# A change to a kernel

A Trainium2 kernel in Tile for eight cores. Each change is traced through the code before it is run; then its result is given, and at the end why.

## The inputs

From the reference program:

~~~python
kernel_name = 'mk_conv_preact_d2_conv_nchw192_122339'
~~~

The reference program's inputs, by name, type and shape, before any split over the cores:

~~~text
x: bfloat16 [2, 192, 64, 64]
L0_conv_w_qkv: bfloat16 [576, 192]
L0_conv_b_qkv: bfloat16 [576]
L0_conv_w_dw: bfloat16 [576, 1, 3, 3]
L0_conv_b_dw: bfloat16 [576]
L0_conv_w_proj: bfloat16 [192, 192]
L0_conv_b_proj: bfloat16 [192]
L0_conv_temperature: bfloat16 [4, 1, 1]
L1_conv_ln_w: bfloat16 [192]
L1_conv_ln_b: bfloat16 [192]
L1_conv_Wq: bfloat16 [192, 192]
L1_conv_Wk: bfloat16 [192, 192]
L1_conv_Wv: bfloat16 [192, 192]
L1_conv_w1: bfloat16 [1]
L1_conv_w2: bfloat16 [1]
~~~

## The kernel

This version passes the check below. Parts that the changes do not touch are left out, as marked.

~~~python
import numpy as np
import ml_dtypes
import concourse.bass as bass
import concourse.tile as tile
from concourse import mybir
F32 = mybir.dt.float32
BF = mybir.dt.bfloat16
AF = mybir.ActivationFunctionType
ALU = mybir.AluOpType
PSUM = bass.MemoryType.PSUM
ET = mybir.EngineType
C = 192
HD = 48
N = 4096
HC = 96
QC = 1024
EPS = 1e-5
def input_shard_spec():
    return {
        "x": ("core_a", None, None, None),
        "L0_conv_temperature": (("core_b", "hbm"), None, None),
    }
# ... lines 23 to 39 left out
def kernel(tc, ins, outs):
    nc = tc.nc
    V, A, T, G, S = nc.vector, nc.scalar, nc.tensor, nc.gpsimd, nc.sync
# ... lines 43 to 49 left out
    with (
        tc.tile_pool(name="sb", bufs=1) as sb,
# ... lines 52 to 54 left out
    ):
        psc = tc.tile_pool(name="ps", bufs=1, space=PSUM)
        ps = psc.__enter__()
        def mt(name):
            return ps.tile([128, 512], F32, tag="m", name=name, bufs=2)
        def at_(name):
            return ps.tile([128, 512], F32, tag="acc", name=name, bufs=2)
        def st(name):
            return ps.tile([128, 2, 512], F32, tag="S", name=name, bufs=2)
        def mm(out, lhsT, rhs, start=True, stop=True, **kw):
            T.matmul(out, lhsT, rhs, start=start, stop=stop, **kw)
        xs = sb.tile([HC, 2, N], BF, name="xs")
# ... lines 67 to 70 left out
        cb = sb.tile([128, 548], BF, name="cb")
        A.dma_start(out=cb[:], in_=cb_d[:])
        I128 = cb[:, 0:128]
        E64 = cb[:, 128:192]
        M2 = cb[0:112, 192:194]
        DUP = cb[0:48, 194:322]
        wq_sb = sb.tile([HD, 3, C], BF, name="wq_sb")
        for t in range(3):
            A.dma_start(out=wq_sb[:, t, :], in_=inp["L0_conv_w_qkv"][bass.ds(hidx * HD + t * C, HD), :])
        prm = sb.tile([HD, 27], BF, name="prm")
# ... lines 81 to 83 left out
        b24 = sb.tile([24, 128], BF, name="b24")
        G.memset(b24[:], 0.0)
        G.dma_start(out=b24[0:12, 0:48], in_=inp["L0_conv_b_qkv"].rearrange("(r p) -> r p", p=48))
        G.dma_start(out=b24[12:24, 0:48], in_=inp["L0_conv_b_dw"].rearrange("(r p) -> r p", p=48))
        tempb = sb.tile([128, 1], BF, name="tempb")
        A.dma_start(out=tempb[:], in_=inp["L0_conv_temperature"].rearrange("a b c -> (a b c)").partition_broadcast(128))
        wp_sb = sb.tile([HC, 2, C], BF, name="wp_sb")
        S.dma_start(out=wp_sb[:], in_=inp["L0_conv_w_proj"].rearrange("(a p) c -> p a c", a=2))
        bp_sb = sb.tile([HC, 2], BF, name="bp_sb")
        S.dma_start(out=bp_sb[:], in_=inp["L0_conv_b_proj"].rearrange("(a p) -> p a", a=2))
        bdv_sb = sb.tile([HD, 4], BF, name="bdv_sb")
        S.dma_start(out=bdv_sb[:], in_=inp["L0_conv_b_dw"][2 * C:3 * C].rearrange("(h p) -> p h", h=4))
        w1_sb = sb.tile([HC, 3, 2, C], BF, name="w1_sb")
        for i, nme in enumerate(("Wq", "Wk", "Wv")):
            S.dma_start(out=w1_sb[:, i], in_=inp["L1_conv_" + nme].rearrange("(a p) c -> p a c", a=2))
        lnb_row = sb.tile([HC, 2, C], BF, name="lnb_row")
        S.dma_start(out=lnb_row[:, 0, :], in_=inp["L1_conv_ln_w"].partition_broadcast(HC))
        S.dma_start(out=lnb_row[:, 1, :], in_=inp["L1_conv_ln_b"].partition_broadcast(HC))
        lnb_col = sb.tile([HC, 2], BF, name="lnb_col")
        S.dma_start(out=lnb_col[:], in_=inp["L1_conv_ln_b"].rearrange("(a p) -> p a", a=2))
        w12 = sb.tile([128, 2], BF, name="w12")
        S.dma_start(out=w12[:, 0:1], in_=inp["L1_conv_w1"].partition_broadcast(128))
        S.dma_start(out=w12[:, 1:2], in_=inp["L1_conv_w2"].partition_broadcast(128))
        l0c = tc.tile_pool(name="l0", bufs=1)
        l0 = l0c.__enter__()
        l0rc = tc.tile_pool(name="l0r", bufs=2)
        l0r = l0rc.__enter__()
        qkp = l0.tile([128, 66, 66], BF, name="qkp")
        vC = l0.tile([112, 66, 64], BF, name="vC")
        vA = l0.tile([112, 66, 64], BF, name="vA")
        vsb = l0.tile([128, 32, 64], BF, name="vsb")
        qd = l0.tile([128, 4, 2, 512], BF, name="qd")
        kh = l0.tile([128, 4, 512], BF, name="kh")
        warm = l0.tile([128, 512], BF, name="warm")
        V.memset(warm[:], 0.0)
        WTr = sb.tile([HC, 2, 256], BF, name="WTr")
        V.memset(WTr[:], 0.0)
        dgv = sb.tile([112, 6, HD], BF, name="dgv")
# ... lines 122 to 132 left out
        G.memset(vA[64:112, :, 63:64], 0.0)
        def warmup(k, name):
            p = st(name)
            for i in range(k):
                mm(p[:, i % 2, :], warm[:, 0:128], warm[:])
        st0 = sb.tile([HC, 12, 6], F32, name="st0")
        sA = sb.tile([HC, 2, 2], F32, name="sA")
        junk = l0.tile([HC, 1024], BF, name="junk")
        cf = sb.tile([128, 224], F32, name="cf")
        G.tensor_copy(cf[:], cb[:, 322:546])
        D2 = cf[:, 96:98]
        G6 = sb.tile([HC, 3, 96], F32, name="G6")
        for k, f in enumerate((1.0 / 6.0, 0.5 / 6.0, 1.0 / (6.0 * N))):
            G.tensor_scalar(G6[:, k, :], cf[0:96, 0:96], f, 1.0, ALU.mult, ALU.mult)
        cmask = sb.tile([128, 1], F32, name="cmask")
        G.tensor_copy(cmask[:], cb[:, 546:547])
        def bnA(q):
            V.bn_stats(st0[:, q, :], xs[:, 0, q * 512:(q + 1) * 512])
        def actA(q):
            sl = slice(q * 1024, (q + 1) * 1024)
            A.activation(junk[:], xs[:, 1, sl], AF.Identity, accum_out=sA[:, 0, q - 2:q - 1])
            A.activation(junk[:], xs[:, 1, sl], AF.Square, accum_out=sA[:, 1, q - 2:q - 1])
# ... lines 155 to 171 left out
        pp = mt("pprm")
        mm(pp[:, 0:27], DUP, prm[:])
        mm(pp[:, 32:56], b24[:], I128[0:24, 0:24])
        prmd = sb.tile([128, 33], F32, name="prmd")
# ... lines 176 to 180 left out
        dg = sb.tile([128, 9, 64], BF, name="dg")
# ... lines 182 to 189 left out
        absT = sb.tile([128, 1], F32, name="absT")
        tempf = sb.tile([128, 1], F32, name="tempf")
        V.tensor_copy(tempf[:], tempb[:])
        V.scalar_tensor_tensor(absT[:], tempf[:], -1.0, tempf[:], ALU.mult, ALU.max)
        biasq = sb.tile([128, 1], F32, name="biasq")
        biask = sb.tile([128, 1], F32, name="biask")
# ... lines 196 to 200 left out
        def group_fin(p, name):
            g = sb.tile([HC, 2, 2], F32, name=name + "_g")
            V.tensor_copy(g[:].rearrange("p a s -> p (a s)"), p[0:96, 0:4])
            var = sb.tile([HC, 2], F32, name=name + "_v")
            V.tensor_tensor(var[:], g[:, :, 0], g[:, :, 0], ALU.mult)
            V.tensor_tensor(var[:], g[:, :, 1], var[:], ALU.subtract)
            V.tensor_scalar(var[:], var[:], 0.0, EPS, ALU.max, ALU.add)
            A.activation(var[:], var[:], AF.Ln)
            r = sb.tile([HC, 2], F32, name=name + "_r")
            A.activation(r[:], var[:], AF.Exp, scale=-0.5)
            return g[:, :, 0], r
        mv = sb.tile([HC, 2, 2], F32, name="mv")
        mq = sb.tile([HC, 2], F32, name="mq")
# ... lines 214 to 217 left out
        pg = mt("pg0")
# ... lines 219 to 224 left out
        WTs = sb.tile([HC, 2, 256], BF, name="WTs")
        V.tensor_scalar(WTs[:, 0, :], WTr[:, 0, :], r0[:, 0:1], None, ALU.mult)
        A.activation(WTs[:, 1, :], WTr[:, 1, :], AF.Identity, scale=r0[:, 1:2])
        mhl = sb.tile([HC, 2, 2], BF, name="mhl")
# ... lines 229 to 233 left out
        biasqk = sb.tile([128, 1], F32, name="biasqk")
# ... lines 235 to 240 left out
        biasv = sb.tile([128, 1], F32, name="biasv")
        V.tensor_tensor(biasv[:], prmd[:, 29:30], pbv[:, 0:1], ALU.subtract)
        V.tensor_tensor(biasv[:], biasv[:], pbv[:, 1:2], ALU.subtract)
        def pre_qk(c, p=None):
            p = mt(f"pqk{c}")[:] if p is None else p
            for a in range(2):
                mm(p, WTs[:, a, 0:128], xs[:, a, c * 512:(c + 1) * 512], start=(a == 0), stop=(a == 1))
            V.tensor_scalar(qkp[:, 1 + 8 * c:9 + 8 * c, 1:65], p.rearrange("p (r w) -> p r w", r=8), biasqk[:], None, ALU.add)
        def pre_v(c, p=None):
            p = mt(f"pv{c}")[:] if p is None else p
            for a in range(2):
                mm(p, WTs[:, a, 128:256], xs[:, a, c * 512:(c + 1) * 512], start=(a == 0), stop=(a == 1))
            r0_, r1_ = 1 + 8 * c, 9 + 8 * c
            if c < 5:
                A.activation(vC[0:64, r0_:r1_, :], p[0:64, :].rearrange("p (r w) -> p r w", r=8), AF.Identity, bias=biasv[0:64])
            else:
                V.tensor_scalar(vC[0:64, r0_:r1_, :], p[0:64, :].rearrange("p (r w) -> p r w", r=8), biasv[0:64], None, ALU.add)
            G.tensor_copy(vC[64:112, r0_ - 1:r1_ - 1, :], vC[0:48, r0_:r1_, :])
            G.tensor_copy(vA[0:64, r0_:r1_, 1:64], vC[0:64, r0_:r1_, 0:63])
            G.tensor_copy(vA[64:112, r0_:r1_, 0:63], vC[0:48, r0_:r1_, 1:64])
        dws = {}
        def dw_taps(i, ks):
            if 0 in ks:
                dws[i] = (mt(f"dq{i}"), mt(f"dk{i}"))
            pq, pk = dws[i]
            for k in ks:
                dy, dx = k // 3, k % 3
                for c in range(2):
                    r = (2 * i + c) * 8 + dy
                    for (pp_, p0) in ((pq, 0), (pk, 64)):
                        mm(pp_[64 * c:64 * c + 64, :], dg[p0:p0 + 48, k, :], qkp[p0:p0 + 48, r:r + 8, dx:dx + 64],
                           start=(k == 0), stop=(k == 8))
        def dw_ev(i):
            pq, pk = dws.pop(i)
            qr = l0r.tile([128, 512], BF, name="qr")
            kr = l0r.tile([128, 512], BF, name="kr")
            if i == 0:
                A.activation(kr[:], pk[:], AF.Identity, bias=biask[:])
            V.tensor_scalar(qr[:], pq[:], biasq[:], None, ALU.add)
            if i > 0:
                V.tensor_scalar(kr[:], pk[:], biask[:], None, ALU.add)
            sq = l0r.tile([128, 2, 512], BF, name="sq")
            V.tensor_tensor(sq[:, 0, :], qr[:], qr[:], ALU.mult)
            V.tensor_tensor(sq[:, 1, :], kr[:], kr[:], ALU.mult)
            dws[i] = (qr, kr, sq)
        def dw_norm(i):
            qr, kr, sq = dws[i]
            pn = mt(f"pn{i}")
            for w in range(2):
                for t in range(4):
                    o = w * 8 + t * 2
                    mm(pn[:, o:o + 2], sq[0:112, w, t * 128:(t + 1) * 128], M2)
            rn = l0r.tile([128, 16], F32, name="rn")
            V.tensor_scalar(rn[:], pn[:, 0:16], 1e-24, None, ALU.max)
            dws[i] = (qr, kr, rn)
        def dw_rn(i):
            qr, kr, rn = dws[i]
            A.activation(rn[:], rn[:], AF.Ln, scale=float(2 ** 24))
            A.activation(rn[:], rn[:], AF.Exp, scale=-0.5)
            V.tensor_scalar(rn[:, 0:8], rn[:, 0:8], float(2 ** 12), None, ALU.mult)
            V.tensor_scalar(rn[:, 8:16], rn[:, 8:16], float(2 ** 12), tempf[:], ALU.mult, ALU.mult)
            R = l0r.tile([128, 16, 64], BF, name="R")
            V.tensor_copy(R[:, 8:16], rn[:, 8:16].unsqueeze(2).to_broadcast([128, 8, 64]))
            V.memset(R[:, 8:16, 48:49], 1.0)
            G.tensor_copy(R[:, 0:8], rn[:, 0:8].unsqueeze(2).to_broadcast([128, 8, 64]))
            G.memset(R[:, 0:8, 48:49], 1.0)
            dws[i] = (qr, kr, R)
        def dw_scale(i):
            qr, kr, R = dws.pop(i)
            for w, raw in ((1, kr), (0, qr)):
                pbc = mt(f"pbc{i}_{w}")
                for t in range(4):
                    o = w * 8 + t * 2
                    mm(pbc[:, t * 128:(t + 1) * 128], R[:, o:o + 2, :].rearrange("p a b -> p (a b)"), I128)
                if w == 0:
                    V.tensor_tensor(qd[:, i, 0, :], raw[:], pbc[:], ALU.mult)
                    V.tensor_copy(qd[0:64, i, 1, :], qd[64:128, i, 0, :])
                    V.tensor_copy(qd[64:128, i, 1, :], qd[0:64, i, 0, :])
                else:
                    V.tensor_tensor(kh[:, i, :], raw[:], pbc[:], ALU.mult)
        def dw_v(i, half):
            if half == 0:
                dws["v", i] = mt(f"dv{i}")
            pv = dws["v", i]
            for t in range(4 * half, 4 * half + 4):
                r = (8 * i + t) * 2
                for k, (src, dr) in enumerate(((vC, 0), (vC, 2), (vA, 0), (vA, 1), (vA, 2))):
                    mm(pv[:, t * 48:(t + 1) * 48], src[:, r + dr:r + dr + 2, :], dgv[:, k, :], start=(k == 0), stop=(k == 4))
            if half == 1:
                dws.pop(("v", i))
                V.tensor_copy(vsb[:, 8 * i:8 * i + 8, 0:48], pv[:, 0:384].rearrange("p (t c) -> p t c", t=8))
        acc_of, s_of, e_of = {}, {}, {}
        def avlag(n):
            vi = SEQ[n][0]
            m = n - VFIRST[vi]
            if vi == 0:
                return 2
            return {0: 5, 1: 4, 2: 4, 3: 3, 4: 3}.get(m, 2)
        def emitS(n):
            vi, g, i, t, par = SEQ[n]
            s = st(f"s{n}")
            s_of[n] = s
            for c in range(2):
                for r in range(2):
                    mm(s[64 * c:64 * c + 64, r, :],
                       kh[64 * r:64 * r + 49, i, t * 128 + 64 * c:t * 128 + 64 * c + 64],
                       qd[64 * r:64 * r + 49, g, par, :])
        def emitE(n):
            s = s_of.pop(n)
            e = l0r.tile([128, 1024], BF, name="e", bufs=7)
            e_of[n] = e
            sf = s[:].rearrange("p a b -> p (a b)")
            A.activation(e[:], sf, AF.Exp)
# ... lines 354 to 366 left out
        WpT = sb.tile([128, 4, C], BF, name="WpT")
        bpp = sb.tile([HC, 2], F32, name="bpp")
        Xcm = sb.tile([97, 2, N], BF, name="Xcm")
        xsq = sb.tile([HC, 2, N], BF, name="xsq")
        Xtm = sb.tile([128, 32, 194], BF, name="Xtm")
        G.memset(Xtm[:, :, 96:97], 1.0)
        G.memset(Xtm[:, :, 193:194], 1.0)
        gram = sb.tile([HC, 2, 97], F32, name="gram")
        def prep_proj(a):
            for hh in range(2):
                p = mt(f"wpt{a}{hh}")
                for h2 in range(2):
                    h = hh * 2 + h2
                    for r in (0, 64):
                        mm(p[r:r + 48, h2 * 96:h2 * 96 + 96], wp_sb[:, a, h * 48:(h + 1) * 48], I128[0:96, 0:96])
                for r in (0, 64):
                    V.tensor_copy(WpT[r:r + 48, 2 * hh:2 * hh + 2, a * HC:(a + 1) * HC], p[r:r + 48, 0:192].rearrange("p (h c) -> p h c", h=2))
        def prep_projb():
            p = mt("pbp")
            for a in range(2):
                for h in range(4):
                    mm(p[0:96, a:a + 1], WpT[0:48, h, a * HC:(a + 1) * HC], bdv_sb[:, h:h + 1], start=(h == 0), stop=(h == 3))
            V.tensor_tensor(bpp[:], p[0:96, 0:2], bp_sb[:], ALU.add)
        fin = {}
        s2g = [l0.tile([128, 512], F32, name=f"s2_{g}") for g in range(4)]
        seen = set()
        def fin_acc(vi):
            g = VIS[vi][0]
            acc = acc_of.pop(vi)
            if g in seen:
                V.tensor_tensor(s2g[g][:], s2g[g][:], acc[0][:], ALU.add)
            else:
                V.tensor_copy(s2g[g][:], acc[0][:])
            seen.add(g)
            V.tensor_tensor(s2g[g][:], s2g[g][:], acc[1][:], ALU.add)
        def fin_den(g):
            s2 = s2g[g]
            pd = mt(f"pd{g}")
            for t in range(4):
                mm(pd[:, 2 * t:2 * t + 2], s2[:, t * 128:(t + 1) * 128], D2)
            rd = l0r.tile([128, 8], F32, name="rd")
            V.reciprocal(rd[:], pd[:, 0:8])
            Rd = l0r.tile([128, 8, 64], BF, name="Rd")
            V.tensor_copy(Rd[:], rd[:].unsqueeze(2).to_broadcast([128, 8, 64]))
            fin[g] = Rd
        def fin_send(g):
            s2, Rd = s2g[g], fin[g]
            pr_ = mt(f"prd{g}")
            for t in range(4):
                mm(pr_[:, t * 128:(t + 1) * 128], Rd[:, 2 * t:2 * t + 2, :].rearrange("p a b -> p (a b)"), I128)
            at = l0r.tile([128, 512], BF, name="at")
            V.tensor_tensor(at[:], s2[:], pr_[:], ALU.mult)
            ag = l0r.tile([128, 8, 512], BF, name="ag")
            with tc.collective(replica_groups=[list(range(8))], shared_outs=[ag[:]], sems=1) as cc:
                (recv,) = cc.sems
                inc = cc.remote_dma_broadcast_einops(ag[:], at[:], remote_sem=recv, repeat="R p f -> S p R f")
                cc.wait_inc(recv, inc, acquire=[ag[:]])
            fin[g] = ag
        def fin_my(g):
            ag = fin[g]
            my = l0r.tile([128, 4, 512], BF, name="my")
            if g < 3:
                G.tensor_copy(my[:], ag[:, bass.ds(bidx * 4, 4), :])
            else:
                V.tensor_copy(my[:, 0:1], ag[:, bass.ds(bidx * 4, 1), :])
                A.copy(my[:, 3:4], ag[:, bass.ds(bidx * 4 + 3, 1), :])
                V.tensor_copy(my[:, 1:3], ag[:, bass.ds(bidx * 4 + 1, 2), :])
            fin[g] = my
        def fin_proj(g, a):
            my = fin[g]
            mk = at_ if g == 3 and a == 1 else mt
            p = [mk(f"pp{g}{a}{c}")[:] for c in range(2)]
            for h in range(4):
                for c in range(2):
                    mm(p[c][0:96, :], WpT[64 * c:64 * c + 48, h, a * HC:(a + 1) * HC],
                       my[64 * c:64 * c + 48, h, :],
                       start=(h == 0), stop=(h == 3 and not (g == 3 and c == 1)))
            for c in range(2):
                ch = 2 * g + c
                sl = slice(ch * 512, (ch + 1) * 512)
                if g == 3 and c == 1:
                    mm(p[c][0:96, :], I128[0:96, 0:96], xs[:, a, sl], start=False, stop=True)
                    A.activation(Xcm[0:96, a, sl], p[c][0:96, :], AF.Identity, bias=bpp[:, a:a + 1])
                    A.activation(xsq[:, a, sl], Xcm[0:96, a, sl], AF.Square)
                else:
                    V.scalar_tensor_tensor(Xcm[0:96, a, sl], p[c][0:96, :], bpp[:, a:a + 1], xs[:, a, sl], ALU.add, ALU.add)
                    G.tensor_tensor(xsq[:, a, sl], Xcm[0:96, a, sl], Xcm[0:96, a, sl], ALU.mult)
        def fin_tr(g, k):
            p = mt(f"px{g}{k}")
            j0 = g * 8 + 2 * k
            for t in range(2):
                j = j0 + t
                for a in range(2):
                    mm(p[:, t * 192 + a * 96:t * 192 + a * 96 + 96], Xcm[0:96, a, j * 128:(j + 1) * 128], I128[0:96, 0:96])
            o = Xtm[:, j0:j0 + 2, :].rearrange("p t (a c) -> p (t a) c", a=2)[:, :, 0:96]
            i_ = p[:, 0:384].rearrange("p (ta c) -> p ta c", ta=4)
            if g == 3 and k % 2 == 1:
                A.copy(o, i_)
            else:
                V.tensor_copy(o, i_)
        def fin_gram(g):
            p = mt(f"gr{g}")
            for j in range(g * 8, g * 8 + 8):
                mm(p[0:96, 0:97], Xtm[:, j, 0:96], Xtm[:, j, 0:97], start=(j == g * 8), stop=False, skip_group_check=True)
                mm(p[0:96, 97:194], Xtm[:, j, 97:193], Xtm[:, j, 97:194], start=False, stop=(j == g * 8 + 7), skip_group_check=True)
            pv_ = p[0:96, 0:194].rearrange("p (a c) -> p a c", a=2)
            if g == 3:
                gram_sums(pv_, e1s)
            elif g == 0:
                V.tensor_copy(gram[:], pv_)
            else:
                V.tensor_tensor(gram[:], gram[:], pv_, ALU.add)
        e1p = sb.tile([HC, 2, 2], F32, name="e1p")
        e1s = sb.tile([HC, 2, 2], F32, name="e1s")
        def gram_sums(src, dst):
            gtmp = sb.tile([HC, 2, 96], F32, name="gtmp" + ("p" if dst is e1p else "s"))
            V.tensor_tensor(gtmp[:], src[:, :, 0:96], I128[0:96, 0:96].unsqueeze(1).to_broadcast([96, 2, 96]), ALU.mult)
            V.tensor_copy(dst[:, :, 0:1], src[:, :, 96:97])
            V.reduce_sum(dst[:, :, 1], gtmp[:], axis=mybir.AxisListType.X)
        def stat_prev():
            gram_sums(gram[:], e1p)
        Wc = sb.tile([HC, 3, 2, C], BF, name="Wc")
        M1T = sb.tile([HC, 2, 2, 97], BF, name="M1T")
        M1Z = sb.tile([HC, 2, C], BF, name="M1Z")
        WvT = sb.tile([HC, 2, C], BF, name="WvT")
        qb = sb.tile([HC, 2, 2], F32, name="qb")
        qbb = sb.tile([HC, 2, 2], BF, name="qbb")
        czq = sb.tile([97, 2], F32, name="czq")
        czb = sb.tile([HC, 2], BF, name="czb")
        WvTh = sb.tile([97, 2, C], BF, name="WvTh")
        ab = sb.tile([128, 2], F32, name="ab")
        tmpw = sb.tile([HC, 2, C], F32, name="tmpw")
        def prep_ab():
            e12 = sb.tile([128, 2], F32, name="e12")
            mx = sb.tile([128, 1], F32, name="mx")
            V.tensor_tensor(mx[:], w12[:, 0:1], w12[:, 1:2], ALU.max)
            V.tensor_scalar(e12[:], w12[:], mx[:], None, ALU.subtract)
            A.activation(e12[:], e12[:], AF.Exp)
            V.tensor_tensor(mx[:], e12[:, 0:1], e12[:, 1:2], ALU.add)
            V.reciprocal(mx[:], mx[:])
            V.tensor_scalar(ab[:], e12[:], mx[:], None, ALU.mult)
        sm = sb.tile([HC, 2], F32, name="sm")
        def prep_w(i):
            V.tensor_tensor(tmpw[:], w1_sb[:, i], lnb_row[:, 0:1, :].to_broadcast([HC, 2, C]), ALU.mult)
            V.reduce_sum(sm[:], tmpw[:], axis=mybir.AxisListType.X)
            V.tensor_scalar(sm[:], sm[:], 1.0 / C, None, ALU.mult)
            V.tensor_tensor(Wc[:, i], tmpw[:], sm[:].unsqueeze(2).to_broadcast([HC, 2, C]), ALU.subtract)
            if i < 2:
                V.tensor_tensor(tmpw[:], w1_sb[:, i], lnb_row[:, 1:2, :].to_broadcast([HC, 2, C]), ALU.mult)
                V.reduce_sum(qb[:, i, :], tmpw[:], axis=mybir.AxisListType.X)
                V.tensor_copy(qbb[:, i, :], qb[:, i, :])
        def prep_m():
            for (dst, l, r_) in (("T", 0, 1), ("Z", 1, 0)):
                p = mt("pm" + dst)
                for cc_ in range(2):
                    for d in range(2):
                        mm(p[0:96, cc_ * 192:(cc_ + 1) * 192], Wc[:, l, d, cc_ * HC:(cc_ + 1) * HC], Wc[:, r_, d, :], start=(d == 0), stop=(d == 1))
                if dst == "T":
                    V.tensor_copy(M1T[:].rearrange("p a b c -> p (a b) c")[:, :, 0:96], p[0:96, 0:384].rearrange("p (k c) -> p k c", k=4))
                else:
                    V.tensor_copy(M1Z[:].rearrange("p a c -> p (a c)"), p[0:96, 0:384])
# ... lines 528 to 542 left out
        def prep_v():
# ... lines 544 to 548 left out
            wvT = sb.tile([HC, 2, C], BF, name="wvT")
# ... lines 550 to 568 left out
        dw_v(0, 1)
        pre_qk(4, at_("pqa4")[:])
        pre_v(4, at_("pva4")[:])
        dw_scale(0)
        prep_ab()
        VIS = [(0, (0, 1)), (1, (0, 1)), (0, (2,)), (1, (2,)), (2, (0, 1, 2)), (0, (3,)), (1, (3,)), (2, (3,)), (3, (0, 1, 2, 3))]
        SEQ, VFIRST, VLAST = [], {}, {}
        for vi, (g, bl) in enumerate(VIS):
# ... lines 577 to 582 left out
        bg = {}
        def at_step(n, *fs):
            bg.setdefault(n, []).extend(fs)
        at_step(0, lambda: dw_taps(1, range(0, 4)))
        at_step(1, lambda: dw_taps(1, range(4, 9)), lambda: dw_ev(1))
        at_step(3, lambda: dw_v(1, 0))
        at_step(4, lambda: dw_norm(1), lambda: dw_v(1, 1))
        at_step(5, lambda: dw_rn(1), lambda: dw_scale(1))
        for (b, i) in ((8, 2), (32, 3)):
            at_step(b + 0, lambda i=i: pre_qk(2 * i + 1))
            at_step(b + 1, lambda i=i: pre_v(2 * i + 1))
            if i < 3:
                at_step(b + 2, lambda i=i: pre_qk(2 * i + 2))
                at_step(b + 3, lambda i=i: pre_v(2 * i + 2))
            o = b + 5
            for q in range(3):
                at_step(o + q, lambda i=i, q=q: dw_taps(i, range(3 * q, 3 * q + 3)))
            at_step(o + 2, lambda i=i: dw_ev(i))
            at_step(o + 6, lambda i=i: dw_norm(i))
            at_step(o + 7, lambda i=i: dw_v(i, 0))
            at_step(o + 8, lambda i=i: dw_rn(i), lambda i=i: dw_v(i, 1))
            at_step(o + 11, lambda i=i: dw_scale(i))
        at_step(48, lambda: G.memset(Xcm[96:97, 0, :], 1.0), lambda: prep_proj(0))
        at_step(50, lambda: prep_proj(1))
        at_step(52, prep_projb)
        for vi in range(8):
            at_step(VLAST[vi] + 2, lambda vi=vi: fin_acc(vi))
        for g, vi in ((0, 5), (1, 6), (2, 7)):
            b = VLAST[vi] + 1
            at_step(b + 4, lambda g=g: fin_den(g))
            at_step(b + 6, lambda g=g: fin_send(g))
            at_step(b + 12, lambda g=g: fin_my(g))
            at_step(b + 15, lambda g=g: fin_proj(g, 0))
            at_step(b + 17, lambda g=g: fin_proj(g, 1))
            for k in range(4):
                at_step(b + 19 + k, lambda g=g, k=k: fin_tr(g, k))
            at_step(b + 25, lambda g=g: fin_gram(g))
        at_step(126, lambda: stat_prev())
        for k, f in zip((50, 52, 54, 57, 59, 61), (lambda: prep_w(0), lambda: prep_w(1), lambda: prep_w(2), prep_m, prep_s, prep_v)):
            at_step(k, f)
        NS = 128
# ... lines 624 to 643 left out
        fin_my(3)
        fin_proj(3, 0)
        fin_proj(3, 1)
        for k in range(4):
            fin_tr(3, k)
        fin_gram(3)
        l0rc.__exit__(None, None, None)
        l0c.__exit__(None, None, None)
        psc.__exit__(None, None, None)
        l1c = tc.tile_pool(name="l1", bufs=1)
        l1 = l1c.__enter__()
        l1rc = tc.tile_pool(name="l1r", bufs=2)
        l1r = l1rc.__enter__()
        psc = tc.tile_pool(name="ps1", bufs=1, space=PSUM)
        ps1 = psc.__enter__()
        def tt_(name):
            return ps1.tile([128, 512], F32, tag="t", name=name, bufs=4)
        def ut_(name):
            return ps1.tile([128, 512], F32, tag="u", name=name, bufs=4)
        pg = tt_("pg1")
        mm(pg[0:96, 0:4], G6[:, 2, :], e1p[:].rearrange("p a s -> p (a s)"), start=True, stop=False)
        mm(pg[0:96, 0:4], G6[:, 2, :], e1s[:].rearrange("p a s -> p (a s)"), start=False, stop=True)
        m1, r1 = group_fin(pg, "g1")
        rm = sb.tile([HC, 2], F32, name="rm")
        V.tensor_tensor(rm[:], r1[:], m1, ALU.mult)
        Xg = l1.tile([HC, 2, QC], BF, name="Xg")
        def make_xg(n):
            for a in range(2):
                V.tensor_scalar(Xg[:, a, n * 512:(n + 1) * 512], Xcm[0:96, a, bass.ds(hidx * QC + n * 512, 512)],
                                r1[:, a:a + 1], rm[:, a:a + 1], ALU.mult, ALU.subtract)
        wst = sb.tile([HC, 2, 2], BF, name="wst")
        wsq = sb.tile([HC, 2, 2], BF, name="wsq")
        r2 = sb.tile([HC, 3, 2], F32, name="r2")
        cst = sb.tile([HC, 2, 2], F32, name="cst")
        rmh = sb.tile([HC, 2, 2], BF, name="rmh")
        onesf = sb.tile([HC, 128], F32, name="onesf")
# ... lines 680 to 694 left out
        cbc = sb.tile([128, 2], F32, name="cbc")
        A.copy(cbc[:], pc[:, 0:2])
        def tok_mm(p, k, sl):
            for a in range(2):
                mm(p[:, 2 * k:2 * k + 2], Xcm[0:96, a, sl], wst[:, a, :], start=(a == 0), stop=False)
            for a in range(2):
                mm(p[:, 2 * k:2 * k + 2], xsq[:, a, sl], wsq[:, a, :], start=False, stop=(a == 1))
        def tok_var(p, k, name):
            mu = sb.tile([128, k], F32, name=name + "_mu")
            e2 = sb.tile([128, k], F32, name=name + "_e2")
            pv_ = p[:, 0:2 * k].rearrange("p (j s) -> p j s", s=2)
            V.tensor_scalar(mu[:], pv_[:, :, 0], cbc[:, 0:1], None, ALU.add)
            V.tensor_scalar(e2[:], pv_[:, :, 1], cbc[:, 1:2], None, ALU.add)
            V.tensor_tensor(mu[:], mu[:], mu[:], ALU.mult)
            V.tensor_tensor(e2[:], e2[:], mu[:], ALU.subtract)
            V.tensor_scalar(e2[:], e2[:], 0.0, EPS, ALU.max, ALU.add)
            A.activation(e2[:], e2[:], AF.Ln)
            return e2
        Qa = l1.tile([97, 2, QC], BF, name="Qa")
        zst = {}
        def own_stats(n):
            p = tt_(f"pown{n}")
            for t in range(4):
                tok_mm(p, t, bass.ds(hidx * QC + n * 512 + t * 128, 128))
            lnq = tok_var(p, 4, f"own{n}")
            rq = sb.tile([128, 4], F32, name=f"rq{n}")
            A.activation(rq[:], lnq[:], AF.Exp, scale=-0.5)
            Rq = l1r.tile([128, 4, 97], BF, name="Rq")
            V.tensor_copy(Rq[:], rq[:].unsqueeze(2).to_broadcast([128, 4, 97]))
            zst[n] = Rq
        def zmm(n, jc):
            p = ut_(f"pq{n}{jc}") if n == 0 else tt_(f"pq{n}{jc}")
            for a in range(2):
                mm(p[0:97, :], M1T[:, a, jc, :], Xg[:, a, n * 512:(n + 1) * 512], start=(a == 0), stop=(a == 1))
            return p
        def rbc_of(n):
            Rq = zst.pop(n)
            p = tt_(f"pbq{n}")
            for t in range(4):
                mm(p[0:97, t * 128:(t + 1) * 128], Rq[:, t, :], I128)
            rbc = l1r.tile([97, 512], F32, name="rbc")
            A.copy(rbc[:], p[0:97, :])
            return rbc
        def qa_fin(n, jc, p, rbc):
            qt_ = l1r.tile([97, 512], F32, name="qt_")
            V.tensor_tensor(qt_[:], p[0:97, :], rbc[:], ALU.mult)
            A.activation(Qa[:, jc, n * 512:(n + 1) * 512], qt_[:], AF.Identity, scale=rcol[:, jc:jc + 1], bias=czr[:, jc:jc + 1])
        own_stats(0)
        pwz = ut_("pwz")
        for cc_ in range(2):
            k = 0
            for z in range(2):
                for hl in range(2):
                    mm(pwz[0:96, cc_:cc_ + 1], M1Z[:, z, cc_ * HC:(cc_ + 1) * HC], rmh[:, z, hl:hl + 1], start=(k == 0), stop=(k == 3))
                    k += 1
        A.copy(M1T[:, :, 0, 96], pwz[0:96, 0:2])
        k = 0
        for z in range(2):
            for hl in range(2):
                mm(pwz[96:97, 8:9], rmh[:, z, hl:hl + 1], czb[:, z:z + 1], start=(k == 0), stop=(k == 3), tile_position=(0, 96), skip_group_check=True)
                k += 1
        A.copy(czq[96:97, 0:1], pwz[96:97, 8:9])
        zp = [None, zmm(0, 1)]
        zp[0] = zmm(0, 0)
        rcol = sb.tile([97, 2], F32, name="rcol")
        G.memset(rcol[:], 1.0)
        G.tensor_copy(rcol[0:96, :], r1[:])
        czr = sb.tile([97, 2], F32, name="czr")
        G.tensor_tensor(czr[:], czq[:], rcol[:], ALU.mult)
        rstd = sb.tile([128, 32], F32, name="rstd")
        rstd15 = sb.tile([128, 32], F32, name="rstd15")
        nlr = sb.tile([128, 32], F32, name="nlr")
        stdb = sb.tile([128, 32], BF, name="stdb")
        def key_mm(j0, j1):
            p = tt_(f"ptk{j0}")
            for j in range(j0, j1):
                tok_mm(p, j - j0, slice(j * 128, (j + 1) * 128))
            return p
        def key_stats(p, j0, j1):
            lv = tok_var(p, j1 - j0, f"key{j0}")
            A.activation(stdb[:, j0:j1], lv[:], AF.Exp, scale=0.5)
            A.activation(rstd[:, j0:j1], lv[:], AF.Exp, scale=-0.5)
            A.activation(rstd15[:, j0:j1], lv[:], AF.Exp, scale=-0.75)
            V.tensor_scalar(nlr[:, j0:j1], lv[:], -0.5, None, ALU.mult)
            V.tensor_copy(Xtm[:, j0:j1, 193], stdb[:, j0:j1])
        pk0 = key_mm(0, 8)
        rbc = rbc_of(0)
        key_stats(pk0, 0, 8)
        qa_fin(0, 1, zp[1], rbc)
        pk1 = key_mm(8, 32)
        for hf in range(2):
            p = ut_(f"pst{hf}")
            for t in range(4):
                mm(p[96:97, t * 128:(t + 1) * 128], stdb[:, hf * 4 + t:hf * 4 + t + 1], I128, tile_position=(0, 96))
            (V.tensor_copy if hf == 0 else A.copy)(Xcm[96:97, 1, hf * 512:(hf + 1) * 512], p[96:97, :])
        qa_fin(0, 0, zp[0], rbc)
        key_stats(pk1, 8, 32)
        pt = ut_("pstd")
        mm(pt[0:24, 0:128], stdb[:, 8:32], I128)
        stdT = sb.tile([24, 128], BF, name="stdT")
        V.tensor_copy(stdT[:], pt[0:24, 0:128])
        S.dma_start(out=Xcm[96:97, 1, 1024:4096].rearrange("o (j t) -> o j t", j=24), in_=stdT[:])
        r1p = sb.tile([HC, 2], F32, name="r1p")
        base = l1.tile([HC, 2, QC], F32, name="base")
        def late_a():
            make_xg(1)
            own_stats(1)
        def late_b():
            rbc = rbc_of(1)
            for jc in range(2):
                qa_fin(1, jc, zmm(1, jc), rbc)
        def late_c():
            for a in range(2):
                V.tensor_scalar(WvTh[0:96, a, :], WvT[:, a, :], r1[:, a:a + 1], None, ALU.mult)
            pr = tt_("pr")
            k = 0
            for a in range(2):
                for hl in range(2):
                    mm(pr[96:97, 0:192], rmh[:, a, hl:hl + 1], WvT[:, a, :], start=(k == 0), stop=(k == 3), tile_position=(0, 96))
                    k += 1
            V.tensor_copy(WvTh[96:97, 0, :], pr[96:97, 0:192])
        def late_d():
            V.tensor_scalar(r1p[:], r1[:], 1.0, None, ALU.add)
            for a in range(2):
                V.tensor_scalar(base[:, a, :], Xcm[0:96, a, bass.ds(hidx * QC, QC)], r1p[:, a:a + 1], rm[:, a:a + 1], ALU.mult, ALU.subtract)
        s1, e1, racc = {}, {}, {}
        CH = [(0, 512), (512, 384), (896, 128)]
        STEPS = [(n, jj) for n in range(len(CH)) for jj in range(16)]
        def S1(k):
            n, jj = STEPS[k]
            q0, w = CH[n]
            s1[k] = []
            for b in range(2):
                j = jj * 2 + b
                s = tt_(f"t{n}_{j}")
                for a in range(2):
                    mm(s[:, 0:w], Xcm[0:97, a, j * 128:(j + 1) * 128], Qa[:, a, q0:q0 + w], start=(a == 0), stop=(a == 1))
                s1[k].append(s)
        def E1(k):
# ... lines 834 to 836 left out
            e = l1r.tile([128, 2, 512], BF, name="e1", bufs=3)
            rr = l1r.tile([128, 2, 512], BF, name="rr", bufs=3)
            r2t = l1r.tile([128, 2, 512], BF, name="r2t", bufs=3)
            def ex(b):
                j = jj * 2 + b
                A.activation(e[:, b, 0:w], s[b][:, 0:w], AF.Exp, bias=nlr[:, j:j + 1], scale=rstd[:, j:j + 1])
            def re(b):
                j = jj * 2 + b
                V.tensor_scalar(rr[:, b, 0:w], s[b][:, 0:w], rstd15[:, j:j + 1], 0.0, ALU.mult, ALU.max)
# ... lines 846 to 866 left out
        def U1(n):
            q0, w = CH[n]
            acc = racc.pop(n)
            U = l1r.tile([128, 4, 194], BF, name="U")
            cn = l1r.tile([128, 4], F32, name="cn")
            tmp = l1r.tile([128, 4, 194], F32, name="utmp")
            for qt in range(w // 128):
                A.activation(tmp[:, qt, :], acc[qt][:, 194:388], AF.Identity, scale=ab[:, 1:2])
                V.reciprocal(cn[:, qt:qt + 1], acc[qt][:, 193:194])
                V.tensor_scalar(cn[:, qt:qt + 1], cn[:, qt:qt + 1], ab[:, 0:1], None, ALU.mult)
                V.scalar_tensor_tensor(U[:, qt, :], acc[qt][:, 0:194], cn[:, qt:qt + 1], tmp[:, qt, :], ALU.mult, ALU.add)
            outq[n] = U
        def O1(n):
            q0, w = CH[n]
            last = n == len(CH) - 1
            U = outq.pop(n)
            UT = l1r.tile([97, 2, 512], BF, name="UT")
# ... lines 884 to 888 left out
            ot = l1r.tile([HC, 2, w], BF, name=f"ot{n}", bufs=1)
# ... lines 890 to 894 left out
            og = l1r.tile([HC, 8, 2 * w], BF, name=f"og{n}", bufs=1)
# ... lines 896 to 900 left out
            for b in range(2):
                for a in range(2):
                    eng = A if last and a == 1 else S
                    eng.dma_start(out=ov[b, a, :, :, q0:q0 + w], in_=og[:, 4 * b:4 * b + 4, a * w:(a + 1) * w])
        late = {4: late_a, 7: late_b, 9: late_c, 11: late_d}
# ... lines 906 to 926 left out
~~~

## The check

Each version is built for the chip and then run in the instruction-level simulator with its race detector on. The run must end, and the outputs must be finite and agree with the reference within bounds. A version can fail by a data race, a semaphore race, a deadlock, NaN or inf, wrong values, a read of memory that it has not written, or a refusal by the build. The simulator fills memory that was never written with NaN and refuses most reads of bytes that still belong to an earlier tile. Tile gives a tile its slot at its first write; tiles of one tag take their slots in the order in which the code first writes them, while other ready work may be reordered; a deadlock over slots is found when the kernel is built.

## Change 1, to the kernel above

~~~diff
--- before.py
+++ after.py
@@ -140,9 +140,9 @@
         junk = l0.tile([HC, 1024], BF, name="junk")
         cf = sb.tile([128, 224], F32, name="cf")
         G.tensor_copy(cf[:], cb[:, 322:546])
-        D2 = cf[:, 96:98]
-        G6 = sb.tile([HC, 3, 96], F32, name="G6")
-        for k, f in enumerate((1.0 / 6.0, 0.5 / 6.0, 1.0 / (6.0 * N))):
+        D2 = cb[:, 418:420]
+        G6 = sb.tile([HC, 4, 96], F32, name="G6")
+        for k, f in enumerate((1.0 / 6.0, 0.5 / 6.0, 1.0 / (6.0 * N), 512.0 / (6.0 * N))):
             G.tensor_scalar(G6[:, k, :], cf[0:96, 0:96], f, 1.0, ALU.mult, ALU.mult)
         cmask = sb.tile([128, 1], F32, name="cmask")
         G.tensor_copy(cmask[:], cb[:, 546:547])
@@ -259,9 +259,9 @@
             G.tensor_copy(vA[0:64, r0_:r1_, 1:64], vC[0:64, r0_:r1_, 0:63])
             G.tensor_copy(vA[64:112, r0_:r1_, 0:63], vC[0:48, r0_:r1_, 1:64])
         dws = {}
-        def dw_taps(i, ks):
+        def dw_taps(i, ks, mk=mt):
             if 0 in ks:
-                dws[i] = (mt(f"dq{i}"), mt(f"dk{i}"))
+                dws[i] = (mk(f"dq{i}"), mk(f"dk{i}"))
             pq, pk = dws[i]
             for k in ks:
                 dy, dx = k // 3, k % 3
@@ -305,9 +305,10 @@
             G.tensor_copy(R[:, 0:8], rn[:, 0:8].unsqueeze(2).to_broadcast([128, 8, 64]))
             G.memset(R[:, 0:8, 48:49], 1.0)
             dws[i] = (qr, kr, R)
-        def dw_scale(i):
-            qr, kr, R = dws.pop(i)
-            for w, raw in ((1, kr), (0, qr)):
+        def dw_scale(i, ws=(1, 0)):
+            qr, kr, R = dws[i]
+            for w in ws:
+                raw = (qr, kr)[w]
                 pbc = mt(f"pbc{i}_{w}")
                 for t in range(4):
                     o = w * 8 + t * 2
@@ -389,6 +390,7 @@
             V.tensor_tensor(bpp[:], p[0:96, 0:2], bp_sb[:], ALU.add)
         fin = {}
         s2g = [l0.tile([128, 512], F32, name=f"s2_{g}") for g in range(4)]
+        s2b = [l0.tile([128, 512], BF, name=f"s2b_{g}") for g in range(4)]
         seen = set()
         def fin_acc(vi):
             g = VIS[vi][0]
@@ -398,19 +400,18 @@
             else:
                 V.tensor_copy(s2g[g][:], acc[0][:])
             seen.add(g)
-            V.tensor_tensor(s2g[g][:], s2g[g][:], acc[1][:], ALU.add)
+            V.tensor_tensor(s2b[g][:] if vi >= 5 else s2g[g][:], s2g[g][:], acc[1][:], ALU.add)
         def fin_den(g):
-            s2 = s2g[g]
             pd = mt(f"pd{g}")
             for t in range(4):
-                mm(pd[:, 2 * t:2 * t + 2], s2[:, t * 128:(t + 1) * 128], D2)
+                mm(pd[:, 2 * t:2 * t + 2], s2b[g][:, t * 128:(t + 1) * 128], D2)
             rd = l0r.tile([128, 8], F32, name="rd")
             V.reciprocal(rd[:], pd[:, 0:8])
             Rd = l0r.tile([128, 8, 64], BF, name="Rd")
             V.tensor_copy(Rd[:], rd[:].unsqueeze(2).to_broadcast([128, 8, 64]))
             fin[g] = Rd
         def fin_send(g):
-            s2, Rd = s2g[g], fin[g]
+            s2, Rd = s2b[g], fin[g]
             pr_ = mt(f"prd{g}")
             for t in range(4):
                 mm(pr_[:, t * 128:(t + 1) * 128], Rd[:, 2 * t:2 * t + 2, :].rearrange("p a b -> p (a b)"), I128)
@@ -432,25 +433,33 @@
                 A.copy(my[:, 3:4], ag[:, bass.ds(bidx * 4 + 3, 1), :])
                 V.tensor_copy(my[:, 1:3], ag[:, bass.ds(bidx * 4 + 1, 2), :])
             fin[g] = my
-        def fin_proj(g, a):
+        stL = sb.tile([HC, 2, 6], F32, name="stL")
+        sL = sb.tile([HC, 2, 2], F32, name="sL")
+        def fin_proj(g, a, hs=(0, 1, 2, 3)):
             my = fin[g]
-            mk = at_ if g == 3 and a == 1 else mt
-            p = [mk(f"pp{g}{a}{c}")[:] for c in range(2)]
-            for h in range(4):
+            if 0 in hs:
+                mk = at_ if g == 3 and a == 1 else mt
+                fin[g, a] = [mk(f"pp{g}{a}{c}")[:] for c in range(2)]
+            p = fin[g, a]
+            for h in hs:
                 for c in range(2):
                     mm(p[c][0:96, :], WpT[64 * c:64 * c + 48, h, a * HC:(a + 1) * HC],
                        my[64 * c:64 * c + 48, h, :],
                        start=(h == 0), stop=(h == 3 and not (g == 3 and c == 1)))
+            if 3 not in hs:
+                return
             for c in range(2):
                 ch = 2 * g + c
                 sl = slice(ch * 512, (ch + 1) * 512)
                 if g == 3 and c == 1:
                     mm(p[c][0:96, :], I128[0:96, 0:96], xs[:, a, sl], start=False, stop=True)
-                    A.activation(Xcm[0:96, a, sl], p[c][0:96, :], AF.Identity, bias=bpp[:, a:a + 1])
-                    A.activation(xsq[:, a, sl], Xcm[0:96, a, sl], AF.Square)
+                    A.activation(Xcm[0:96, a, sl], p[c][0:96, :], AF.Identity, bias=bpp[:, a:a + 1], accum_out=sL[:, a, 0:1])
+                    A.activation(xsq[:, a, sl], Xcm[0:96, a, sl], AF.Square, accum_out=sL[:, a, 1:2])
                 else:
                     V.scalar_tensor_tensor(Xcm[0:96, a, sl], p[c][0:96, :], bpp[:, a:a + 1], xs[:, a, sl], ALU.add, ALU.add)
                     G.tensor_tensor(xsq[:, a, sl], Xcm[0:96, a, sl], Xcm[0:96, a, sl], ALU.mult)
+                    if g == 3:
+                        V.bn_stats(stL[:, a, :], Xcm[0:96, a, sl])
         def fin_tr(g, k):
             p = mt(f"px{g}{k}")
             j0 = g * 8 + 2 * k
@@ -460,24 +469,26 @@
                     mm(p[:, t * 192 + a * 96:t * 192 + a * 96 + 96], Xcm[0:96, a, j * 128:(j + 1) * 128], I128[0:96, 0:96])
             o = Xtm[:, j0:j0 + 2, :].rearrange("p t (a c) -> p (t a) c", a=2)[:, :, 0:96]
             i_ = p[:, 0:384].rearrange("p (ta c) -> p ta c", ta=4)
-            if g == 3 and k % 2 == 1:
+            if g == 3:
                 A.copy(o, i_)
             else:
                 V.tensor_copy(o, i_)
-        def fin_gram(g):
-            p = mt(f"gr{g}")
-            for j in range(g * 8, g * 8 + 8):
+        def fin_gram(g, half):
+            if half == 0:
+                fin["gr", g] = mt(f"gr{g}")
+            p = fin["gr", g]
+            for k in range(4):
+                j = g * 8 + half * 4 + k
                 mm(p[0:96, 0:97], Xtm[:, j, 0:96], Xtm[:, j, 0:97], start=(j == g * 8), stop=False, skip_group_check=True)
                 mm(p[0:96, 97:194], Xtm[:, j, 97:193], Xtm[:, j, 97:194], start=False, stop=(j == g * 8 + 7), skip_group_check=True)
+            if half == 0:
+                return
             pv_ = p[0:96, 0:194].rearrange("p (a c) -> p a c", a=2)
-            if g == 3:
-                gram_sums(pv_, e1s)
-            elif g == 0:
+            if g == 0:
                 V.tensor_copy(gram[:], pv_)
             else:
                 V.tensor_tensor(gram[:], gram[:], pv_, ALU.add)
         e1p = sb.tile([HC, 2, 2], F32, name="e1p")
-        e1s = sb.tile([HC, 2, 2], F32, name="e1s")
         def gram_sums(src, dst):
             gtmp = sb.tile([HC, 2, 96], F32, name="gtmp" + ("p" if dst is e1p else "s"))
             V.tensor_tensor(gtmp[:], src[:, :, 0:96], I128[0:96, 0:96].unsqueeze(1).to_broadcast([96, 2, 96]), ALU.mult)
@@ -569,7 +580,9 @@
         dw_v(0, 1)
         pre_qk(4, at_("pqa4")[:])
         pre_v(4, at_("pva4")[:])
+        dw_taps(1, range(9), at_)
         dw_scale(0)
+        dw_ev(1)
         prep_ab()
         VIS = [(0, (0, 1)), (1, (0, 1)), (0, (2,)), (1, (2,)), (2, (0, 1, 2)), (0, (3,)), (1, (3,)), (2, (3,)), (3, (0, 1, 2, 3))]
         SEQ, VFIRST, VLAST = [], {}, {}
@@ -583,11 +596,11 @@
         bg = {}
         def at_step(n, *fs):
             bg.setdefault(n, []).extend(fs)
-        at_step(0, lambda: dw_taps(1, range(0, 4)))
-        at_step(1, lambda: dw_taps(1, range(4, 9)), lambda: dw_ev(1))
-        at_step(3, lambda: dw_v(1, 0))
-        at_step(4, lambda: dw_norm(1), lambda: dw_v(1, 1))
-        at_step(5, lambda: dw_rn(1), lambda: dw_scale(1))
+        at_step(1, lambda: dw_v(1, 0))
+        at_step(2, lambda: dw_norm(1))
+        at_step(3, lambda: dw_v(1, 1))
+        at_step(4, lambda: dw_rn(1), lambda: dw_scale(1, (1,)))
+        at_step(5, lambda: dw_scale(1, (0,)))
         for (b, i) in ((8, 2), (32, 3)):
             at_step(b + 0, lambda i=i: pre_qk(2 * i + 1))
             at_step(b + 1, lambda i=i: pre_v(2 * i + 1))
@@ -595,13 +608,15 @@
                 at_step(b + 2, lambda i=i: pre_qk(2 * i + 2))
                 at_step(b + 3, lambda i=i: pre_v(2 * i + 2))
             o = b + 5
-            for q in range(3):
-                at_step(o + q, lambda i=i, q=q: dw_taps(i, range(3 * q, 3 * q + 3)))
-            at_step(o + 2, lambda i=i: dw_ev(i))
-            at_step(o + 6, lambda i=i: dw_norm(i))
-            at_step(o + 7, lambda i=i: dw_v(i, 0))
-            at_step(o + 8, lambda i=i: dw_rn(i), lambda i=i: dw_v(i, 1))
-            at_step(o + 11, lambda i=i: dw_scale(i))
+            for q in range(5):
+                at_step(o + q, lambda i=i, q=q: dw_taps(i, range(2 * q, min(9, 2 * q + 2))))
+            at_step(o + 4, lambda i=i: dw_ev(i))
+            at_step(o + 8, lambda i=i: dw_norm(i))
+            at_step(o + 9, lambda i=i: dw_v(i, 0))
+            at_step(o + 10, lambda i=i: dw_rn(i))
+            at_step(o + 11, lambda i=i: dw_v(i, 1))
+            at_step(o + 13, lambda i=i: dw_scale(i, (1,)))
+            at_step(o + 14, lambda i=i: dw_scale(i, (0,)))
         at_step(48, lambda: G.memset(Xcm[96:97, 0, :], 1.0), lambda: prep_proj(0))
         at_step(50, lambda: prep_proj(1))
         at_step(52, prep_projb)
@@ -612,11 +627,13 @@
             at_step(b + 4, lambda g=g: fin_den(g))
             at_step(b + 6, lambda g=g: fin_send(g))
             at_step(b + 12, lambda g=g: fin_my(g))
-            at_step(b + 15, lambda g=g: fin_proj(g, 0))
-            at_step(b + 17, lambda g=g: fin_proj(g, 1))
+            for a in range(2):
+                for hh in range(2):
+                    at_step(b + 15 + 2 * a + hh, lambda g=g, a=a, hh=hh: fin_proj(g, a, (2 * hh, 2 * hh + 1)))
             for k in range(4):
-                at_step(b + 19 + k, lambda g=g, k=k: fin_tr(g, k))
-            at_step(b + 25, lambda g=g: fin_gram(g))
+                at_step(b + 20 + k, lambda g=g, k=k: fin_tr(g, k))
+            for k in range(2):
+                at_step(b + 27 + k, lambda g=g, k=k: fin_gram(g, k))
         at_step(126, lambda: stat_prev())
         for k, f in zip((50, 52, 54, 57, 59, 61), (lambda: prep_w(0), lambda: prep_w(1), lambda: prep_w(2), prep_m, prep_s, prep_v)):
             at_step(k, f)
@@ -644,9 +661,20 @@
         fin_my(3)
         fin_proj(3, 0)
         fin_proj(3, 1)
+        mvL = sb.tile([HC, 2, 2], F32, name="mvL")
+        mqL = sb.tile([HC, 2], F32, name="mqL")
+        for a in range(2):
+            V.bn_aggr(mvL[:, a, :], stL[:, a, :])
+        V.tensor_tensor(mqL[:], mvL[:, :, 0], mvL[:, :, 0], ALU.mult)
+        V.tensor_tensor(mvL[:, :, 1], mqL[:], mvL[:, :, 1], ALU.add)
+        pgL = mt("pgL")
+        mm(pgL[0:96, 0:4], G6[:, 2, :], e1p[:].rearrange("p a s -> p (a s)"), start=True, stop=False)
+        mm(pgL[0:96, 0:4], G6[:, 3, :], mvL[:].rearrange("p a s -> p (a s)"), start=False, stop=False)
+        mm(pgL[0:96, 0:4], G6[:, 2, :], sL[:].rearrange("p a s -> p (a s)"), start=False, stop=True)
+        m1, r1 = group_fin(pgL, "g1")
         for k in range(4):
             fin_tr(3, k)
-        fin_gram(3)
+        warmup(8, "wc")
         l0rc.__exit__(None, None, None)
         l0c.__exit__(None, None, None)
         psc.__exit__(None, None, None)
@@ -660,10 +688,6 @@
             return ps1.tile([128, 512], F32, tag="t", name=name, bufs=4)
         def ut_(name):
             return ps1.tile([128, 512], F32, tag="u", name=name, bufs=4)
-        pg = tt_("pg1")
-        mm(pg[0:96, 0:4], G6[:, 2, :], e1p[:].rearrange("p a s -> p (a s)"), start=True, stop=False)
-        mm(pg[0:96, 0:4], G6[:, 2, :], e1s[:].rearrange("p a s -> p (a s)"), start=False, stop=True)
-        m1, r1 = group_fin(pg, "g1")
         rm = sb.tile([HC, 2], F32, name="rm")
         V.tensor_tensor(rm[:], r1[:], m1, ALU.mult)
         Xg = l1.tile([HC, 2, QC], BF, name="Xg")
@@ -739,28 +763,6 @@
             qt_ = l1r.tile([97, 512], F32, name="qt_")
             V.tensor_tensor(qt_[:], p[0:97, :], rbc[:], ALU.mult)
             A.activation(Qa[:, jc, n * 512:(n + 1) * 512], qt_[:], AF.Identity, scale=rcol[:, jc:jc + 1], bias=czr[:, jc:jc + 1])
-        own_stats(0)
-        pwz = ut_("pwz")
-        for cc_ in range(2):
-            k = 0
-            for z in range(2):
-                for hl in range(2):
-                    mm(pwz[0:96, cc_:cc_ + 1], M1Z[:, z, cc_ * HC:(cc_ + 1) * HC], rmh[:, z, hl:hl + 1], start=(k == 0), stop=(k == 3))
-                    k += 1
-        A.copy(M1T[:, :, 0, 96], pwz[0:96, 0:2])
-        k = 0
-        for z in range(2):
-            for hl in range(2):
-                mm(pwz[96:97, 8:9], rmh[:, z, hl:hl + 1], czb[:, z:z + 1], start=(k == 0), stop=(k == 3), tile_position=(0, 96), skip_group_check=True)
-                k += 1
-        A.copy(czq[96:97, 0:1], pwz[96:97, 8:9])
-        zp = [None, zmm(0, 1)]
-        zp[0] = zmm(0, 0)
-        rcol = sb.tile([97, 2], F32, name="rcol")
-        G.memset(rcol[:], 1.0)
-        G.tensor_copy(rcol[0:96, :], r1[:])
-        czr = sb.tile([97, 2], F32, name="czr")
-        G.tensor_tensor(czr[:], czq[:], rcol[:], ALU.mult)
         rstd = sb.tile([128, 32], F32, name="rstd")
         rstd15 = sb.tile([128, 32], F32, name="rstd15")
         nlr = sb.tile([128, 32], F32, name="nlr")
@@ -777,23 +779,46 @@
             A.activation(rstd15[:, j0:j1], lv[:], AF.Exp, scale=-0.75)
             V.tensor_scalar(nlr[:, j0:j1], lv[:], -0.5, None, ALU.mult)
             V.tensor_copy(Xtm[:, j0:j1, 193], stdb[:, j0:j1])
+        pwz = ut_("pwz")
+        for cc_ in range(2):
+            k = 0
+            for z in range(2):
+                for hl in range(2):
+                    mm(pwz[0:96, cc_:cc_ + 1], M1Z[:, z, cc_ * HC:(cc_ + 1) * HC], rmh[:, z, hl:hl + 1], start=(k == 0), stop=(k == 3))
+                    k += 1
+        k = 0
+        for z in range(2):
+            for hl in range(2):
+                mm(pwz[96:97, 8:9], rmh[:, z, hl:hl + 1], czb[:, z:z + 1], start=(k == 0), stop=(k == 3), tile_position=(0, 96), skip_group_check=True)
+                k += 1
+        A.copy(M1T[:, :, 0, 96], pwz[0:96, 0:2])
+        A.copy(czq[96:97, 0:1], pwz[96:97, 8:9])
+        own_stats(0)
         pk0 = key_mm(0, 8)
+        zp = [None, zmm(0, 1)]
+        zp[0] = zmm(0, 0)
+        rcol = sb.tile([97, 2], F32, name="rcol")
+        G.memset(rcol[:], 1.0)
+        G.tensor_copy(rcol[0:96, :], r1[:])
+        czr = sb.tile([97, 2], F32, name="czr")
+        G.tensor_tensor(czr[:], czq[:], rcol[:], ALU.mult)
         rbc = rbc_of(0)
         key_stats(pk0, 0, 8)
         qa_fin(0, 1, zp[1], rbc)
-        pk1 = key_mm(8, 32)
         for hf in range(2):
             p = ut_(f"pst{hf}")
             for t in range(4):
                 mm(p[96:97, t * 128:(t + 1) * 128], stdb[:, hf * 4 + t:hf * 4 + t + 1], I128, tile_position=(0, 96))
             (V.tensor_copy if hf == 0 else A.copy)(Xcm[96:97, 1, hf * 512:(hf + 1) * 512], p[96:97, :])
         qa_fin(0, 0, zp[0], rbc)
-        key_stats(pk1, 8, 32)
-        pt = ut_("pstd")
-        mm(pt[0:24, 0:128], stdb[:, 8:32], I128)
-        stdT = sb.tile([24, 128], BF, name="stdT")
-        V.tensor_copy(stdT[:], pt[0:24, 0:128])
-        S.dma_start(out=Xcm[96:97, 1, 1024:4096].rearrange("o (j t) -> o j t", j=24), in_=stdT[:])
+        def late_k():
+            pk1 = key_mm(8, 32)
+            key_stats(pk1, 8, 32)
+            pt = tt_("pstd")
+            mm(pt[0:24, 0:128], stdb[:, 8:32], I128)
+            stdT = sb.tile([24, 128], BF, name="stdT")
+            V.tensor_copy(stdT[:], pt[0:24, 0:128])
+            S.dma_start(out=Xcm[96:97, 1, 1024:4096].rearrange("o (j t) -> o j t", j=24), in_=stdT[:])
         r1p = sb.tile([HC, 2], F32, name="r1p")
         base = l1.tile([HC, 2, QC], F32, name="base")
         def late_a():
@@ -902,7 +927,7 @@
                 for a in range(2):
                     eng = A if last and a == 1 else S
                     eng.dma_start(out=ov[b, a, :, :, q0:q0 + w], in_=og[:, 4 * b:4 * b + 4, a * w:(a + 1) * w])
-        late = {4: late_a, 7: late_b, 9: late_c, 11: late_d}
+        late = {0: late_k, 4: late_a, 7: late_b, 9: late_c, 11: late_d}
         S1(0)
         for k in range(len(STEPS)):
             n, jj = STEPS[k]
~~~

### Trace

1. Hunks in order.
   - D2 becomes `cb[:, 418:420]` (BF); G6 grows to four slices.
   - `dw_taps` gains `mk`; `dw_scale` gains `ws` and no longer pops `dws`.
   - New BF tiles `s2b`; `fin_acc` writes its last add there, and `fin_den`/`fin_send` read them.
   - `stL`, `sL` are new; `fin_proj` is split by `hs`, and group 3 takes statistics.
   - `fin_tr(3)` is all ScalarE; `fin_gram` is split in halves; `e1s` is gone.
   - Prologue `dw_taps(1, range(9), at_)` and `dw_ev(1)`: tag `acc`.
   - Step table renumbered.
   - New `mvL`, `mqL`, `pgL` (tag `m`) and `warmup(8, "wc")` (tag `S`); `pg1` removed.
   - `pwz`, `own_stats(0)`, `pk0` reordered; the stats for keys 8..31 move to `late_k` at late step 0, with `pstd` on tag `t`.

2. D2. `cf` is a copy of `cb[:, 322:546]`, so `cf[:, 96:98]` equals `cb[:, 418:420]`. In `fin_den` both matmul operands are now BF, and so is the pair `Rd`, `I128` in `fin_send`. No fp32/bf16 mix arises in the printed lines.

3. Is `s2b[g]` written before every read? With 16 blocks of 8 steps (NS = 128), VLAST is 15, 31, 39, 47, 71, 79, 87, 95, 127. Visits 5, 6, 7, 8 are the last of g = 0, 1, 2, 3, which matches `vi >= 5`. For g=0, visits 0 and 2 build `s2g[0]`; visit 5 adds acc[0] to it, then writes `s2b[0]` at step 81; `fin_den(0)` runs at step 84. For g=2, the write is at 97 and the read at 100. For g=3, visit 8 copies acc[0] to `s2g[3]` and adds into `s2b[3]`. Its call lies in the left-out tail; it is not guessed at. The rounding is one bf16 step on values that `at` already rounds to bf16.

4. Prologue taps. i=1 touches qkp rows (2+c)*8+dy to +8: from 16 to row 33 inclusive. `pre_qk(4, ...)` wrote rows 33..40 just before. Tag `acc` has two slots: pqa4 and pva4, then dq1 and dk1. The former are freed by their evacuations, the latter by `dw_ev(1)`, which needs only V and free `qr`/`kr`/`sq` slots (two each, i=0 and i=1). The attention accumulators then follow. No cycle. Row tiles 0 and 64 write pq and pk respectively, separate banks.

5. `dw_scale` without pop: `dws[i]` keeps (qr, kr, R) for the second call; slots are governed by accesses, and `dw_scale(1, (0,))` reads R and qr at step 5 before any i=2 write. kh[:,1] is written at step 4 and first needed by S of n=8; tag `S` has two slots, which makes a lookahead of four implausible. vsb block 1 is complete at step 3. qd[:,1] is written at step 5, needed at n=16. For i=2: taps 13..17, scale 26 and 27, needed at 32. For i=3: taps 37..41, scale 50 and 51, needed at 72.

6. Can a split group holding both `m` slots block another first write? `fin_proj(0,0)` holds two from 95 to 96, and (0,1) from 97 to 98. g=1: 103–104, 105–106; g=2: 111–112, 113–114. At 103 the list has `fin_tr(0,3)` ahead of `fin_proj(1,0)`, because g=0 is appended first; 111 is alike. den(2) at 100 and send(2) at 102 fall outside. Gram holds one slot over 107–108, 115–116, 123–124; at 108 and 116 its second half precedes `fin_tr`. dv1 spans steps 1–3 with pn1 taking the other slot at 2. dv3 ends at 48 before `prep_proj(0)`. No allocation sits between two halves without a slot.

7. Gram halves. start is true only at j == g*8, on the first matmul of the bank; the second column group uses start=False on cleared bits and overwrites, the form the Trainium skill's PSUM page gives for two groups in one bank on disjoint columns. Half 1 continues with no `first_mm` in that bank between. `stat_prev` at 126 follows gram(2,1) at 124.

8. New group statistics: are the numbers the same? e1p holds sums over 3072 tokens. Chunk 6 gives mean and variance over 512; `mvL[:, :, 1]` becomes mean²+var, and slice 3 has 512/(6N). Chunk 7 gives raw sums in `sL[:, a, 0]` and `sL[:, a, 1]`, scaled by 1/(6N). Total tokens 3072+512+512 = 4096. Layout "p a s" agrees across e1p, mvL and sL. stL and sL are filled for a=0 and 1 by `fin_proj(3, a)`, whose default `hs` contains both 0 and 3. The operands are all F32 in SBUF, and the pgL chain is one accumulation group with start on the first. `accum_out` goes to F32. bn_stats takes 512 elements, the width already used in `bnA`.

9. `warmup(8, "wc")`: `warm` is in l0, which closes after it. Each matmul has start=True and fits one bank; nothing reads it. Later ps1 tiles on those banks wait through Tile's releases.

10. Reordered L1 head. pwz columns 0:2 on partitions 0..95 and column 8 on partition 96 are in different quadrants, each group complete before the next start on its own quadrant. `M1T[:, :, 0, 96]` is copied before `zmm(0, 0)`, and `czq[96:97, 0:1]` before czr. `tok_mm`, cbc and rmh precede. zp uses tag `u`: pwz, pq01, pq00, then pst0, pst1; pwz's readers are two ScalarE copies that depend on none of the later tiles.

11. `late_k`: is any read ahead of its writes? Keys 8..31 first appear at S1(4), columns 1024 on, and E1(4). `late` key 0 runs in the first trip; the loop body is left out, but the two-tile steps on four `t` slots allow a lookahead of about one. pk1 may find t0_0..t0_3 holding all four slots; E1(0) frees two and reads nlr and rstd columns 0 and 1, while `late_k` writes columns 8..31. pstd waits on stdb, which comes from ptk8, so no circle forms. The S-queue DMA into Xcm row 96 is ordered before S1(4) by Tile. S1(0) reads columns 0..255 only, filled by pst0.

12. Space: s2b adds 4096 bytes per partition and the rest under 600, less the dropped gtmp. The printed l0 and l0r tiles come to about 109 KB and sb to about 86 KB, well under 208 KiB, with some tiles unseen.

13. No fault is found. The riskiest access is the late write of Xcm row 96 and stdb for keys 8..31, closed by `late = {0: late_k, ...}` standing ahead of S1(4). The remaining doubt is the left-out tail for visit 8, which has to reach `s2b[3]`. The forecast is that the version passes.

Verdict before the run: it passes the check (chance of passing: 86 in 100).

### Result

The version passed the check.

## Why change 1 passed

A near version deadlocked:

~~~text
concourse.bass_interp.DeadlockException: Deadlock detected!
Tile pp111_2355 (needed by I-2357, InstMatmult from kernel.py::65) is waiting for a slot of tag 'm' of pool 'ps' (bufs=2); all of that tag's slots are held by gr0_2345, pp110_2354.
If the tiles on a line above must be live at the same time, raise bufs= for their tag or give some of them another tag.
Core 0, ins I-2358, InstMatmult from kernel.py::65 deadlocked waiting for instruction I-2357, InstMatmult from kernel.py::65 to start in instruction I-2358
Core 0, ins I-2359, InstMatmult from kernel.py::65 deadlocked waiting for instruction I-2357, InstMatmult from kernel.py::65 to start in instruction I-2359
[cut]
~~~

From that version to this one:

~~~diff
--- before.py
+++ after.py
@@ -634,5 +634,5 @@
                 at_step(b + 20 + k, lambda g=g, k=k: fin_tr(g, k))
             for k in range(2):
-                at_step(b + 25 + k, lambda g=g, k=k: fin_gram(g, k))
+                at_step(b + 27 + k, lambda g=g, k=k: fin_gram(g, k))
         at_step(126, lambda: stat_prev())
         for k, f in zip((50, 52, 54, 57, 59, 61), (lambda: prep_w(0), lambda: prep_w(1), lambda: prep_w(2), prep_m, prep_s, prep_v)):
~~~

The step table is where this could most easily have broken. Both projection halves of a group hold two tiles of tag `m`, which has `bufs=2`, and a split `fin_gram` holds one more across two steps.

For g=0, `b` is 80. In the near version `b + 25 + k` put the gram at steps 105 and 106. For g=1, `b` is 88, so `fin_proj(1, 1, ...)` also runs at 105 and 106. At 105 gr0 takes one slot and pp110 the other. pp111 then has none, and gr0 is freed only after the second gram half and its evacuation, which the code writes after pp111's first matmul. The message says this: pp111_2355 waits, and gr0_2345 and pp110_2354 hold the slots.

With `b + 27 + k` the halves fall at 107 and 108, after the projections of 103 to 106 and before those of 111 to 114. At 108 the second half is listed ahead of `fin_tr(1, 0)`. g=1 repeats this at 115 and 116; the halves of g=2 fall at 123 and 124, after every projection in the step table.

The two slots of tag `m` are in the code, and the message confirms them; it also shows matmuls I-2358 and I-2359 waiting for I-2357, pp111's first, to start. A deadlock over slots is found when the kernel is built, so the near version gave no program.

On a chip. No chip run of this version is shown, and a pass in the simulator leaves that open.

The trace in hindsight. The forecast was right. Step 6 decided it: it lists the gram spans 107–108, 115–116 and 123–124 against the projection spans and checks the order inside steps 108 and 116.

Step 12 is slightly low where the printed l0 and l0r tiles "come to about 109 KB". Recounted, l0 is 57,352 bytes and l0r 55,488, so 112,840 in all, about 110 KiB. False in the same step is "well under 208 KiB": with about 86 KB for sb the printed tiles come to about 196 KiB, which leaves only about 12 KiB for the tiles that are not shown.

Step 13 calls the late write of Xcm row 96 "the riskiest access". The near version shows the gram's place in the step table to be the fragile point.

Step 11 rests on a guessed lookahead in the left-out loop, step 3 on the left-out tail for visit 8, and step 5 on the left-out SEQ fill. The pass settles these doubts for the simulator only.

To carry over. When a routine that holds a PSUM tile is split over two steps of a schedule, list every tile of that tag first written between the halves, in code order, and compare the live count with `bufs`.
